# A change to a kernel

A Trainium2 kernel in raw Bass. Each change is traced through the code before it is run; then its result is given, and at the end why.

## The inputs

From the reference program:

~~~python
kernel_name = 'mk_decoder_preln_d4_seqx_r8_42da43'
~~~

The reference program's inputs, by name, type and shape:

~~~text
x: float32 [128, 64, 128]
ctx_1024: float32 [128, 64, 128]
mask_Bx1xSxS2_bf0: bool [128, 1, 64, 64]
L0_attn_Wq: float32 [128, 128]
L0_attn_Wk: float32 [128, 128]
L0_attn_Wv: float32 [128, 128]
L0_attn_Wo: float32 [128, 128]
L0_attn_bo: float32 [128]
L0_attn_Aq: float32 [16, 128]
L0_attn_Bq: float32 [128, 16]
L0_attn_Ak: float32 [16, 128]
L0_attn_Bk: float32 [128, 16]
L0_attn_Av: float32 [16, 128]
L0_attn_Bv: float32 [128, 16]
L0_attn_Ao: float32 [16, 128]
L0_attn_Bo: float32 [128, 16]
L0_xattn_w_q: float32 [128, 128]
L0_xattn_b_q: float32 [128]
L0_xattn_w_k: float32 [128, 128]
L0_xattn_b_k: float32 [128]
L0_xattn_w_v: float32 [128, 128]
L0_xattn_b_v: float32 [128]
L0_xattn_w_o: float32 [128, 128]
L0_xattn_b_o: float32 [128]
L0_ffn_gate_weight: float32 [64, 128]
L0_ffn_e_bias: float32 [64]
L0_ffn_w1: float32 [64, 64, 128]
L0_ffn_w2: float32 [64, 128, 64]
L0_ffn_w3: float32 [64, 64, 128]
L0_ffn_shared_gate: float32 [128, 128]
L0_ffn_shared_up: float32 [128, 128]
L0_ffn_shared_down: float32 [128, 128]
L1_attn_qkv_w: float32 [384, 128]
L1_attn_qkv_b: float32 [384]
L1_attn_proj_w: float32 [128, 128]
L1_attn_proj_b: float32 [128]
L1_attn_rel_pos_emb: float32 [255, 128]
L1_xattn_Wq: float32 [128, 128]
L1_xattn_bq: float32 [128]
L1_xattn_Wk: float32 [128, 128]
L1_xattn_bk: float32 [128]
L1_xattn_Wv: float32 [128, 128]
L1_xattn_bv: float32 [128]
L1_xattn_gamma: float32 [128]
L1_xattn_beta: float32 [128]
L1_ffn_w_gate: float32 [512, 128]
L1_ffn_w_up: float32 [512, 128]
L1_ffn_w_down: float32 [128, 512]
L2_attn_wq: float32 [128, 128]
L2_attn_wk: float32 [32, 128]
L2_attn_wv: float32 [32, 128]
L2_attn_wo: float32 [128, 128]
L2_xattn_wq: float32 [128, 128]
L2_xattn_wk: float32 [128, 128]
L2_xattn_wv: float32 [128, 128]
L2_xattn_wo: float32 [128, 128]
L2_xattn_bo: float32 [128]
L2_ffn_gate_w: float32 [16, 128]
L2_ffn_up_w: float32 [16, 512, 128]
L2_ffn_up_b: float32 [16, 512]
L2_ffn_gw: float32 [16, 512, 128]
L2_ffn_gb: float32 [16, 512]
L2_ffn_down_w: float32 [16, 128, 512]
L2_ffn_down_b: float32 [16, 128]
L2_ffn_sh_gate_w: float32 [256, 128]
L2_ffn_sh_up_w: float32 [256, 128]
L2_ffn_sh_down_w: float32 [128, 256]
L3_attn_Wq: float32 [128, 128]
L3_attn_bq: float32 [128]
L3_attn_Wk: float32 [8, 128]
L3_attn_Wv: float32 [8, 128]
L3_attn_bv: float32 [8]
L3_attn_Wo: float32 [128, 128]
L3_attn_bo: float32 [128]
L3_xattn_wq_w: float32 [128, 128]
L3_xattn_wq_b: float32 [128]
L3_xattn_wk_w: float32 [128, 128]
L3_xattn_wk_b: float32 [128]
L3_xattn_wv_w: float32 [128, 128]
L3_xattn_wv_b: float32 [128]
L3_xattn_wo_w: float32 [128, 128]
L3_xattn_wo_b: float32 [128]
L3_xattn_ln_g: float32 [128]
L3_xattn_ln_b: float32 [128]
L3_ffn_Wq: float32 [128, 128]
L3_ffn_Wk: float32 [128, 128]
L3_ffn_Wv: float32 [128, 128]
L3_ffn_Wo: float32 [128, 128]
L3_ffn_g1: float32 [128]
L3_ffn_b1: float32 [128]
L3_ffn_g2: float32 [128]
L3_ffn_b2: float32 [128]
L3_ffn_Wg: float32 [128, 8]
L3_ffn_W1: float32 [8, 128, 64]
L3_ffn_W2: float32 [8, 64, 128]
~~~

## The kernel

This version passes the check below. Parts that the changes do not touch are left out, as marked.

~~~python
from contextlib import ExitStack, contextmanager
import numpy as np
import concourse.bass as bass
from concourse import mybir
F32 = mybir.dt.float32
U8 = mybir.dt.uint8
U32 = mybir.dt.uint32
I32 = mybir.dt.int32
BF16 = mybir.dt.bfloat16
ALU = mybir.AluOpType
ACT = mybir.ActivationFunctionType
AX = mybir.AxisListType
P = 128
D = 128
S = 64
B = 128
T = B * S
TILES = T // P
QUADS = TILES // 4
QW = 4 * P
# ... lines 21 to 50 left out
def lasting_semaphores(k, new):
# ... lines 52 to 59 left out
    k.f_xn = new("f_xn")
    k.f_xT_psum = new("f_xT_psum")
    k.f_xT = new("f_xT")
# ... lines 63 to 85 left out
    k.b_xq_done = new("b_xq_done")
    k.b_xr_done = new("b_xr_done")
    k.b_pause_h = new("b_pause_h")
    k.b_pause_x = new("b_pause_x")
    k.f_neg = new("f_neg")
    k.f_nmr = new("f_nmr")
    k.b_scaled = new("b_scaled")
    k.b_down = new("b_down")
    k.b_hscaled = new("b_hscaled")
    k.b_res = new("b_res")
    k.b_gate = new("b_gate")
    k.b_xT = new("b_xT")
    k.b_hT = new("b_hT")
    k.bit_loaded = new("bit_loaded")
def dense_moe_semaphores(k, new):
    k.m_chain = new("m_chain")
    k.m_gate = new("m_gate")
    k.m_less = new("m_less")
    k.m_exp = new("m_exp")
    k.m_hidden = new("m_hidden")
    k.m_hT_psum = new("m_hT_psum")
    k.m_h_done = new("m_h_done")
    k.m_held = new("m_held")
    k.m_down = new("m_down")
    k.m_res = new("m_res")
    k.m_hT = new("m_hT")
def routed_semaphores(k, new):
    k.x_out_ready = [new("x_out0"), new("x_out1")]
    k.w_out_ready = [new("w_out0"), new("w_out1")]
    k.score_ready = new("score_ready")
    k.f_neg = new("f_neg")
    k.f_nmr = new("f_nmr")
    k.sig_ready = new("sig_ready")
    k.down_ready = new("down_ready")
    k.gated_ready = new("gated_ready")
    k.up_ready = new("up_ready")
    k.hidden_ready = new("hidden_ready")
    k.res_ready = new("res_ready")
    k.gate_ready = new("gate_ready")
    k.logit_ready = new("logit_ready")
    k.spill_ready = new("spill_ready")
    k.zero_ready = new("zero_ready")
    k.counts_out = new("counts_out")
    k.row64_ready = new("row64_ready")
    k.cum_ready = [new("cum0"), new("cum1")]
    k.step_done = new("step_done")
    k.cols_done = new("cols_done")
    k.shift_done = new("shift_done")
    k.ends_le = new("ends_le")
    k.row_psum = new("row_psum")
    k.row_cmp = new("row_cmp")
    k.row_tile = new("row_tile")
    k.row_sum = new("row_sum")
    k.tokenchain_ready = new("tokenchain_ready")
    k.reload_ready = new("reload_ready")
    k.pause_gather = new("pause_gather")
    k.pause_add = new("pause_add")
def small_experts_semaphores(k, new):
    k.r_chain = new("r_chain")
    k.r_group = new("r_group")
    k.r_selected = new("r_selected")
    k.r_w_raw = new("r_w_raw")
    k.r_cum = new("r_cum")
    k.r_cum_psum = new("r_cum_psum")
    k.e_y = new("e_y")
    k.e_index = new("e_index")
    k.e_xT_psum = new("e_xT_psum")
    k.e_col = new("e_col")
    k.e_scaled = new("e_scaled")
    k.e_added = new("e_added")
    k.e_sindex = new("e_sindex")
    k.e_sig = new("e_sig")
    k.e_gated = new("e_gated")
    k.e_h3 = new("e_h3")
    k.e_hid = new("e_hid")
    k.e_xT = new("e_xT")
    k.e_h1 = new("e_h1")
    k.e_w_ready = [new(f"e_w{b}") for b in range(4)]
    k.e_x_ready = [new(f"e_x{b}") for b in range(4)]
def large_experts_semaphores(k, new):
# ... lines 166 to 171 stand in the diff
    k.c_psum = new("c_psum")
    k.c_chain2 = new("c_chain2")
    k.c_total = new("c_total")
    k.g_biased = new("g_biased")
    k.g_index = new("g_index")
    k.g_xT_psum = new("g_xT_psum")
    k.g_col = new("g_col")
    k.g_scaled = new("g_scaled")
    k.g_added = [new("g_added0"), new("g_added1")]
    k.g_sindex = new("g_sindex")
    k.g_y = new("g_y")
    k.g_silu = new("g_silu")
    k.g_up = new("g_up")
    k.g_hid = new("g_hid")
    k.g_xT = new("g_xT")
    k.g_gate = new("g_gate")
    k.g_w_ready = [new("g_w0"), new("g_w1")]
    k.g_x_ready = [new("g_x0"), new("g_x1")]
class Kernel:
    pass
@contextmanager
def phase(k, *makers):
    handles = []
    k.phases += 1
    def new(name):
        handles.append(k.nc.alloc_semaphore(name=f"{name}_phase{k.phases}"))
        return handles[-1]
    for semaphores in makers:
        semaphores(k, new)
    yield
    k.nc.clear_and_free_semaphores(handles)
    k.nc.all_engine_barrier()
def tile_pipeline(eng, step, depth, count=TILES, unroll=2):
    lead = -(-depth // unroll) * unroll
    rounds = count // unroll
    for it in range(lead):
        step(it, it % unroll, count)
    with eng.Fori(lead // unroll, rounds) as group:
        for u in range(unroll):
            step(unroll * group + u, u, None)
    for it in range(unroll * rounds, count + depth - 1):
        step(it, it % unroll, count)
def ends_free(it, par):
    return it - par + 2
def active(it, back, ends):
    return ends is None or 0 <= it - back < ends
def positive(value):
    return not isinstance(value, int) or value > 0
NB = 3
CHAINS = [["L0_attn", "L0_xattn"], ["L1_attn", "L1_xattn"], ["L2_attn", "L2_xattn"], ["L3_attn", "L3_xattn", "L3_ffn"]]
def signals(name):
    names = ["mv_part", "mean_done", "mv_done", "var_done", "rstd_done", "nmr_done", "xn_done", "kT_done", "xT_done",
             "kblock_done", "first_rows", "s2_psum", "exp_done", "v_done", "o_psum", "on_done"]
    if name in CROSS:
        names += ["ctx_loaded", "loads_passed"]
    if name != "L1_xattn":
        names += ["oT_done", "y_read"]
    if name != "L3_xattn":
        names += ["low_rows", "s1_psum", "mT_done", "max_raw", "max_rest", "max_done", "inv_done"]
    if name in OUT_BIAS or name in POST_NORM:
        names += ["bias_done"]
    if name in POST_NORM:
        names += ["held_done", "post_mv_part", "post_mean_done", "post_mv_done", "post_var_done", "post_rstd_done",
                  "post_nmr_done", "post_scaled", "post_gained", "post_done"]
    if name == "L1_xattn":
        names += ["guard_pause", "v_raw", "v_high_done", "v_low_done", "guard_done", "max_guarded", "sum_done", "z_stored", "z_loaded",
                  "post_sum"]
    if name == "L3_xattn":
        names += ["mask_done"]
    if name == "L3_ffn":
        names += ["pre_mv_part", "pre_mv_done", "pre_var_done", "pre_rstd_done", "pre_held"]
    return names
PRENORM = 2
def depth_of(name):
    return {"L1_xattn": 12, "L3_xattn": 10}.get(name, 8)
def mix_back(name):
    return 6 if name == "L1_xattn" else 5
def post_back(name):
    return {"L1_xattn": 9, "L3_xattn": 7}[name]
def upto(it, back, ends, count=TILES):
# ... lines 252 to 320 left out
        for it in range(at, self.total + (depth or depth_of(self.names[-1])) - 1):
            step(it, it % NB)
def after(eng, c, signal, it, back, each=1):
# ... lines 324 to 331 left out
def moment(name, signal, it, back, later=0):
# ... lines 333 to 372 left out
        tile_pipeline(sp, step, depth_of(name), unroll=NB)
# ... lines 374 to 376 left out
def attention_pool(k, pool, c):
    nc = k.nc
    def step(it, par):
# ... lines 380 to 446 left out
        if norm is not None:
            name, xt = norm.name, stream_of(k, norm.name)[:, norm.columns()]
            after(pool, c, "held_done" if name == "L1_xattn" else "xn_done", it, 1)
            if name in POST_NORM:
                kept = k.held[:, norm.columns()]
# ... lines 452 to 459 left out
def stream_of(k, name):
    return k.held if name == "L3_ffn" else k.x
# ... lines 462 to 474 left out
def attention_pe(k, pe, c):
# ... lines 476 to 479 left out
    def add_rows(part, bank, keys, bk):
        if part.name == "L1_attn":
            pick, table = k.ident, (k.relposT if keys else k.relpos)[:, 512 * bk:512 * bk + 512]
# ... lines 483 to 522 left out
    def mix(part, buf, hh):
        for u in range(2):
            h = 8 * u + hh
            at = head_pos(h // GH, h % GH)
            for b in range(2):
                r = 1 - b if part.softmax and u else b
                rows = slice(S * r, S * r + S)
                mm = nc.tensor.matmul(k.ps_o[S * b:S * b + S, u, S * hh:S * hh + S],
                                      k.probT[rows, buf, at:at + S],
# ... lines 532 to 534 left out
    def step(it, par):
# ... lines 536 to 543 left out
        mm = None
# ... lines 545 to 557 left out
        if turn is not None:
            after(pe, c, "on_done", it, 6)
            mm = nc.tensor.transpose(k.ps_oT, k.o[:, b6, :], k.ident)
        if mm is not None:
            mm.then_inc(c.yv_psum, 1)
        mm = None
# ... lines 564 to 585 left out
        if norm is not None:
            after(pe, c, "xn_done", it, 1)
            mm = nc.tensor.transpose(k.ps_xT, k.xn[:, b1, :], k.ident)
# ... lines 589 to 634 left out
def attention_act(k, act, c):
    nc = k.nc
    def step(it, par):
# ... lines 638 to 642 left out
        if turn is not None:
# ... lines 644 to 647 left out
            nc.scalar.activation(k.oT[:, b6, :], k.ps_oT, ACT.Copy).then_inc(turn.did["oT_done"], 1)
        if value is not None and value.name not in VALUE_BIAS:
# ... lines 650 to 652 left out
            nc.scalar.activation(values(k, b3), heads_of(k.ps_v), ACT.Copy).then_inc(value.did["v_done"], 1)
        if norm is not None or project is not None or soft is not None:
            act.wait_ge(c.front_psum, c.fronts(it))
        if soft is not None:
            nc.scalar.activation(k.mT[:, b4, :], k.ps_mT, ACT.Copy).then_inc(soft.did["mT_done"], 1)
        if norm is not None:
# ... lines 659 to 663 left out
            else:
                if not norm.cross:
                    nc.scalar.activation(k.xnT[:, b1, P:P + S], k.ps_xT[:, 0:S], ACT.Copy)
                nc.scalar.activation(k.xnT[:, b1, 0:P], k.ps_xT, ACT.Copy).then_inc(norm.did["xT_done"], 1)
        if project is not None:
# ... lines 669 to 671 left out
            else:
                nc.scalar.activation(k.qT[:, b2, :], k.ps_q, ACT.Copy)
# ... lines 674 to 676 left out
            else:
                nc.scalar.activation(k.kT[:, b2, :], k.ps_k, ACT.Copy).then_inc(project.did["kT_done"], 1)
        if start is not None:
# ... lines 680 to 684 left out
            if start.name == "L1_xattn":
                nc.scalar.activation(k.held[:, start.columns()], k.x[:, start.columns()], ACT.Identity,
                                     scale=k.rstd[:, par, 0:1], bias=k.nmr[:, par, 0:1]).then_inc(start.did["held_done"], 1)
        if plain is not None:
            after(act, c, "o_psum", it, 5)
            nc.scalar.activation(k.o[:, b5, :].rearrange("p (u h d) -> p u h d", u=2, d=HD),
                                 mixed(k)[:, :, :, 0:HD], ACT.Copy).then_inc(plain.did["on_done"], 1)
# ... lines 692 to 697 left out
        if soft is not None:
            after(act, c, "s2_psum", it, 4)
            nc.scalar.activation(k.probT[:, b4, :], k.s2.rearrange("p c n -> p (c n)"), ACT.Exp).then_inc(
                soft.did["guard_done" if soft.name == "L1_xattn" else "exp_done"], 1)
    c.run(act, step)
def attention_dve(k, dve, c):
    nc = k.nc
    def post_sums(part, back, it, par):
        name, buf = part.name, (par - back) % NB
        post, kept = k.post[:, buf, :], k.held[:, part.columns()]
# ... lines 708 to 723 left out
    def joint_sums(start, part, back, it, par):
# ... lines 725 to 728 left out
        nc.vector.tensor_tensor(post, k.z[:, par, :], k.held[:, part.columns()], ALU.add).then_inc(part.did["post_sum"], 1)
# ... lines 730 to 753 left out
    def step(it, par):
# ... lines 755 to 762 left out
        if early is not None:
            buf = (par + PRENORM - 1) % NB
            after(dve, c, "pre_rstd_done", it, 1 - PRENORM)
            nc.vector.tensor_scalar(k.held[:, early.columns()], k.x[:, early.columns()], k.pre[:, buf, 0:1],
# ... lines 767 to 781 left out
        if value is not None and value.name in VALUE_BIAS:
# ... lines 783 to 815 left out
        if guard is not None:
            after(dve, c, "guard_done", it, 5)
            nc.vector.tensor_scalar(k.probT[:, b5, :], k.probT[:, b5, :], 0.0, None,
# ... lines 819 to 850 left out
        if plain is not None:
# ... lines 852 to 857 left out
            nc.vector.tensor_tensor(k.probT[:, b4, :].rearrange("p (h s) -> p h s", h=HEADS),
# ... lines 859 to 889 left out
        self.before, self.length, self.passed = tile * length, length, 0
# ... lines 891 to 897 left out
def bitlinear_weights(k, ps):
    nc = k.nc
    with nc.Block() as block:
# ... lines 901 to 904 left out
        def _(dve):
# ... lines 906 to 911 left out
            nc.vector.tensor_copy(k.ident_bf[:, :], k.ident).then_inc(k.bw_sum, 1)
# ... lines 913 to 948 left out
def quad_moments(k, dve, m, stream, it, par):
    nc, g = k.nc, m * TILES + 4 * it
    if positive(it - 1):
        dve.wait_ge(k.f_xn, g - 4)
# ... lines 953 to 958 left out
def bitlinear_pass(k, ps, m):
# ... lines 960 to 968 left out
    with nc.Block() as block:
# ... lines 970 to 993 left out
        def _(dve):
            def step(it, par, ends):
# ... lines 996 to 1004 left out
                if active(it, 1, ends):
# ... lines 1006 to 1008 left out
                    dve.wait_ge(k.f_xn, m * TILES + 4 * t + 4)
# ... lines 1010 to 1046 left out
        def _(pe):
# ... lines 1048 to 1063 left out
            def step(it, par, ends):
# ... lines 1065 to 1084 left out
                if active(it, 1, ends):
# ... lines 1086 to 1089 left out
                    for q in range(4):
                        mm = nc.tensor.transpose(ps[:, 4, 0:QW // 2].bitcast(BF16)[:, q * P:(q + 1) * P],
# ... lines 1092 to 1095 left out
        def _(act):
            def step(it, par, ends):
# ... lines 1098 to 1113 left out
                if active(it, 3, ends):
                    t = it - 3
                    for q in range(4):
# ... lines 1117 to 1119 left out
                        nc.scalar.activation(k.b_hqT[:, q, :], ps[:, [5, 7][q % 2], 0:INNER // 2].bitcast(BF16),
                                             ACT.Copy).then_inc(k.b_hT, 1)
                if active(it, 0, ends):
# ... lines 1123 to 1125 left out
                    nc.scalar.activation(k.pause_act[:, 0:1], k.eps[:, 0:1], ACT.Copy)
                    for q in range(4):
                        nc.scalar.activation(k.b_xn[:, par, q * P:(q + 1) * P], k.x[:, bass.ds((4 * it + q) * P, P)],
                                             ACT.Identity, scale=k.q_rstd[:, par, q:q + 1],
                                             bias=k.q_nmr[:, par, q:q + 1]).then_inc(k.f_xn, 1)
                if active(it, 1, ends):
# ... lines 1132 to 1135 left out
                    nc.scalar.activation(k.b_xqT[:, b, :], ps[:, 4, 0:QW // 2].bitcast(BF16), ACT.Copy).then_inc(k.b_xT, 1)
# ... lines 1137 to 1139 left out
def dense_moe_pass(k, ps, m):
    nc = k.nc
    GL = 15
    front = k.tf(m) * TILES
    def hT_bank(q):
        return ps[:, 4 + q % 2, :]
    with nc.Block() as block:
        @block.sync
        def _(sp):
            def step(it, par, ends):
                if active(it, 2, ends):
                    t = it - 2
                    sp.wait_ge(k.m_res, t + 1)
                    sp.dma_start(k.d["out"][bass.ds(t * QW, QW), :].rearrange("(q p) c -> p q c", p=P),
                                 k.x[:, bass.ds(t * QW, QW)].rearrange("p (q c) -> p q c", q=4)).then_inc(k.stored, 16)
# ... lines 1155 to 1163 left out
        def _(dve):
# ... lines 1165 to 1207 left out
            def step(it, par, ends):
                if active(it, 0, ends):
                    quad_stats(k, dve, m, k.held, it, par)
                if active(it, 0, ends):
                    if positive(front + 4 * it - 4):
                        dve.wait_ge(k.f_xT_psum, front + 4 * it - 4)
                    quad_norm(k, dve, m, k.held, it, par, k.q_xn[:, par, :])
# ... lines 1215 to 1226 left out
                if active(it, 2, ends):
                    t = it - 2
                    xt = k.x[:, bass.ds(t * QW, QW)]
                    nc.vector.tensor_tensor(xt, xt, k.held[:, bass.ds(t * QW, QW)], ALU.add).then_inc(k.m_held, 1)
# ... lines 1231 to 1235 left out
        def _(pe):
            def transposes(t, q):
# ... lines 1238 to 1240 left out
                for c in range(4):
                    mm = nc.tensor.transpose(hT_bank(q)[:, c * P:(c + 1) * P], k.m_h[q][:, c * P:(c + 1) * P], k.ident)
# ... lines 1243 to 1251 left out
            def step(it, par, ends):
                if active(it, 1, ends):
                    t, b = it - 1, 1 - par
                    pe.wait_ge(k.f_xT, front + 4 * t + 4)
                    for q in range(4):
                        mm = nc.tensor.matmul(ps[:, 7, ME * q:ME * (q + 1)], k.q_xnT[:, b, q * P:(q + 1) * P],
                                              k.moe_gate[:, :], start=True, stop=True)
                    mm.then_inc(k.m_gate, 1)
                    for q in range(4):
                        if positive(4 * t + q - 3):
                            pe.wait_ge(k.m_h_done, 4 * t + q - 3)
                        nc.tensor.matmul(ps[:, q, :], k.q_xnT[:, b, q * P:(q + 1) * P], k.moe_w1[:, :], start=True,
                                         stop=True).then_inc(k.m_hidden, 1)
                if active(it, 0, ends):
                    pe.wait_ge(k.f_xn, m * TILES + 4 * it + 4)
                    if positive(front + 4 * it):
                        pe.wait_ge(k.f_xT, front + 4 * it)
                    if positive(GL * (it - 1) + 1):
                        pe.wait_ge(k.m_chain, GL * (it - 1) + 1)
                    for q in range(4):
                        mm = nc.tensor.transpose(ps[:, 7, q * P:(q + 1) * P], k.q_xn[:, par, q * P:(q + 1) * P], k.ident)
                    mm.then_inc(k.f_xT_psum, 4)
# ... lines 1274 to 1282 left out
        def _(act):
            def step(it, par, ends):
# ... lines 1285 to 1288 left out
                if active(it, 0, ends):
                    act.wait_ge(k.f_xT_psum, front + 4 * it + 4)
                    if positive(4 * (it - 1)):
                        act.wait_ge(k.m_hidden, 4 * (it - 1))
                    nc.scalar.activation(k.q_xnT[:, par, :], ps[:, 7, :], ACT.Identity, scale=k.norm_cols[:, 2:3],
                                         bias=k.norm_cols[:, 3:4]).then_inc(k.f_xT, 4)
                if active(it, 2, ends):
                    t = it - 2
                    for q in range(4):
# ... lines 1298 to 1300 left out
                        nc.scalar.activation(k.m_hTs[q], hT_bank(q), ACT.Copy).then_inc(k.m_hT, 1)
            tile_pipeline(act, step, 3, count=QUADS)
class Routed:
    def __init__(self, name, experts, blocks, shared, scratch):
        self.name = name
        self.E = experts
# ... lines 1307 to 1311 left out
def quad_stats(k, dve, m, stream, it, par):
    nc, g = k.nc, m * TILES + 4 * it
    if positive(g - 4):
        dve.wait_ge(k.f_xn, g - 4)
# ... lines 1316 to 1324 left out
def quad_pool(k, pool, m, it, par):
    nc, g = k.nc, m * TILES + 4 * it
    pool.wait_ge(k.f_var, g + 4)
    if positive(g - 4):
        pool.wait_ge(k.f_xn, g - 4)
    nc.gpsimd.tensor_tensor(k.q_rstd[:, par, :], k.q_vareps[:, par, :], k.half_power[:, 0:1].broadcast_to([P, 4]),
                            ALU.pow).then_inc(k.f_rstd, 4)
def quad_norm(k, dve, m, stream, it, par, out):
    nc, g = k.nc, m * TILES + 4 * it
    dve.wait_ge(k.f_rstd, g + 4)
    for q in range(4):
        nc.vector.tensor_scalar(out[:, q * P:(q + 1) * P], stream[:, bass.ds((4 * it + q) * P, P)],
                                k.q_meanvar[:, par, q, 0:1], k.q_rstd[:, par, q:q + 1], ALU.subtract,
                                ALU.mult).then_inc(k.f_xn, 1)
def route_pass(k, ps, m, r):
    nc = k.nc
    E = r.E
    CL = 56
    GL = 1
    front = k.tf(m) * TILES
# ... lines 1345 to 1347 left out
    with nc.Block() as block:
        @block.gpsimd
        def _(pool):
# ... lines 1351 to 1366 left out
            def groups(t, b):
                pool.wait_ge(k.score_ready, t + 1)
                if positive(t - 1):
                    pool.wait_ge(k.r_chain, CL * (t - 1))
                nc.gpsimd.tensor_tensor(by_tile(k.r_sfc2[:, b, :]), by_tile(k.r_score[:, b, :]),
                                        k.e_bias[:, :].rearrange("p (o e) -> p o e", o=1).broadcast_to([P, 4, E]),
                                        ALU.add).then_inc(k.r_group, 1)
            def weigh(t, b):
                pool.wait_ge(k.r_selected, t + 1)
                if positive(8 * (t - b)):
                    pool.wait_ge(k.w_out_ready[b], 8 * (t - b))
                nc.gpsimd.tensor_tensor(k.r_w[:, b, :], k.r_score[:, b, :], k.r_sel[:, b, :],
# ... lines 1379 to 1388 left out
        def _(sp):
            def step(it, par, ends):
                if active(it, 1, ends):
                    t, b = it - 1, 1 - par
                    rows = r.table[bass.ds(4 * t * P, 4 * P), :].rearrange("(q p) c -> p q c", p=P)
                    sp.wait_ge(k.f_xn, m * TILES + 4 * t + 4)
                    sp.dma_start(rows[:, :, 0:D], k.q_xn[:, b, :].rearrange("p (q c) -> p q c", q=4)
                                 ).then_inc(k.x_out_ready[b], 16)
                if active(it, 2, ends):
# ... lines 1398 to 1400 left out
                    sp.dma_start(rows[:, :, D:D + E], k.r_w[:, b, 0:4 * E].rearrange("p (q e) -> p q e", q=4)
                                 ).then_inc(k.w_out_ready[b], 16)
                if active(it, 3, ends):
                    sp.wait_ge(k.res_ready, it - 2)
                    sp.dma_start(k.x_dram[bass.ds((it - 3) * QW, QW), :].rearrange("(q p) c -> p q c", p=P),
                                 k.x[:, bass.ds((it - 3) * QW, QW)].rearrange("p (q c) -> p q c", q=4)
# ... lines 1407 to 1409 left out
            for b in range(2):
                sp.wait_ge(k.x_out_ready[b], 8 * QUADS)
                sp.wait_ge(k.w_out_ready[b], 8 * QUADS)
        @block.vector
        def _(dve):
            nc.vector.memset(k.r_carry[:, :], 0.0).then_inc(k.r_cum, 1)
            def stats(it, par):
                g = m * TILES + 4 * it
                if positive(it - 1):
                    dve.wait_ge(k.f_xn, g - 4)
# ... lines 1420 to 1430 left out
            def residual(t):
                dve.wait_ge(k.down_ready, t + 1)
                xt = k.x[:, bass.ds(t * QW, QW)]
                nc.vector.tensor_tensor(xt, xt, ps[:, 6, :], ALU.add).then_inc(k.res_ready, 1)
            def route(t, b):
# ... lines 1436 to 1473 left out
                for q in range(4):
                    nc.vector.max(k.r_top[:, 8 * q:8 * q + 8], sfc[:, E * q:E * (q + 1)]).then_inc(k.r_chain, 1)
# ... lines 1476 to 1478 left out
                for q in range(4):
                    nc.vector.match_replace(left[:, E * q:E * (q + 1)], k.r_top[:, 8 * q:8 * q + 8],
                                            sfc[:, E * q:E * (q + 1)], LOWEST).then_inc(k.r_chain, 1)
# ... lines 1482 to 1494 left out
                nc.vector.scalar_tensor_tensor(by_tile(w), by_tile(w), ROUTE_SCALE,
                                               k.r_sum[:, 4:8].rearrange("p (q o) -> p q o", o=1).broadcast_to([P, 4, E]),
# ... lines 1497 to 1507 left out
        def _(pe):
            def step(it, par, ends):
                if active(it, 1, ends):
                    t, b = it - 1, 1 - par
                    xT = k.q_xnT[:, b, :]
                    pe.wait_ge(k.f_xT, front + 4 * t + 4)
                    if positive(t):
                        pe.wait_ge(k.score_ready, t)
                    for q in range(4):
                        mm = nc.tensor.matmul(ps[:, 4, E * q:E * (q + 1)], xT[:, q * P:(q + 1) * P], k.router[r.name][:, :],
                                              start=True, stop=True)
                    mm.then_inc(k.logit_ready, 1)
                if active(it, 3, ends):
                    t, b = it - 3, 1 - par
                    pe.wait_ge(k.r_selected, t + 1)
                    pe.wait_ge(k.r_cum, 2 * t + 1)
                    for q in range(4):
                        mm = nc.tensor.matmul(ps[0:E, 5, q * P:QW], k.r_sel[:, b, E * q:E * (q + 1)],
                                              k.consts[:, C_UPPER:C_UPPER + QW - q * P], start=q == 0, stop=q == 3,
                                              skip_group_check=True)
                    mm.then_inc(k.r_cum_psum, 1)
                if active(it, 0, ends):
                    pe.wait_ge(k.f_xn, m * TILES + 4 * it + 4)
                    if positive(front + 4 * it):
                        pe.wait_ge(k.f_xT, front + 4 * it)
                    for q in range(4):
                        mm = nc.tensor.transpose(ps[:, 7, q * P:(q + 1) * P], k.q_xn[:, par, q * P:(q + 1) * P], k.ident)
                    mm.then_inc(k.f_xT_psum, 4)
                if active(it, 2, ends):
                    t, b = it - 2, par
                    pe.wait_ge(k.hidden_ready, t + 1)
                    if positive(t):
                        pe.wait_ge(k.res_ready, t)
                    for q in range(4):
                        mm = nc.tensor.matmul(ps[:, 6, q * P:(q + 1) * P], hidden[:, b, q * P:(q + 1) * P],
                                              k.sh_down[r.name][:, 0, :], start=True, stop=True)
                    mm.then_inc(k.down_ready, 1)
                if active(it, 1, ends):
                    t = it - 1
                    if positive(t):
                        pe.wait_ge(k.sig_ready, t)
                    nc.tensor.matmul(ps[:, 0, :], k.sh_gate[r.name][:, 0:P], xT, start=True, stop=True).then_inc(k.gate_ready, 1)
                    if positive(t):
                        pe.wait_ge(k.hidden_ready, t)
                    nc.tensor.matmul(ps[:, 2, :], k.sh_up[r.name][:, 0:P], xT, start=True, stop=True).then_inc(k.up_ready, 1)
            tile_pipeline(pe, step, 4, count=QUADS)
        @block.scalar
        def _(act):
            def step(it, par, ends):
                if active(it, 0, ends):
                    act.wait_ge(k.f_nmr, it + 1)
                    if positive(8 * (it - par)):
                        act.wait_ge(k.x_out_ready[par], 8 * (it - par))
                    if positive(front + 4 * it - 4):
                        act.wait_ge(k.f_xT_psum, front + 4 * it - 4)
                    nc.scalar.activation(k.pause_act[:, 0:1], k.eps[:, 0:1], ACT.Copy)
                    for q in range(4):
                        nc.scalar.activation(k.q_xn[:, par, q * P:(q + 1) * P], k.x[:, bass.ds((4 * it + q) * P, P)],
                                             ACT.Identity, scale=k.q_rstd[:, par, q:q + 1],
                                             bias=k.q_nmr[:, par, q:q + 1]).then_inc(k.f_xn, 1)
                if active(it, 1, ends):
                    t, b = it - 1, 1 - par
                    act.wait_ge(k.logit_ready, t + 1)
                    if positive(t - 1):
                        act.wait_ge(k.r_w_raw, t - 1)
                    nc.scalar.activation(k.r_score[:, b, 0:4 * E], ps[:, 4, 0:4 * E], ACT.Sigmoid).then_inc(k.score_ready, 1)
                if active(it, 3, ends):
                    t = it - 3
                    act.wait_ge(k.r_cum_psum, t + 1)
                    act.wait_ge(k.r_cum, 2 * t + 1)
                    nc.scalar.activation(k.held[0:E, bass.ds(t * QW, QW)], ps[0:E, 5, :], ACT.Identity,
                                         bias=k.r_carry[0:E, 0:1]).then_inc(k.r_cum, 1)
                    act.wait_ge(k.r_cum, 2 * t + 2)
                    nc.scalar.activation(k.r_carry[0:E, 0:1], ps[0:E, 5, QW - 1:QW], ACT.Identity,
                                         bias=k.r_carry[0:E, 0:1]).then_inc(k.r_cum, 1)
                if active(it, 0, ends):
                    act.wait_ge(k.f_xT_psum, front + 4 * it + 4)
                    if positive(it - 1):
                        act.wait_ge(k.up_ready, it - 1)
                    nc.scalar.activation(k.q_xnT[:, par, :], ps[:, 7, :], ACT.Copy).then_inc(k.f_xT, 4)
                if active(it, 1, ends):
                    t, b = it - 1, 1 - par
                    act.wait_ge(k.gate_ready, t + 1)
                    if positive(t - 1):
                        act.wait_ge(k.down_ready, t - 1)
                    nc.scalar.activation(hidden[:, b, :], ps[:, 0, :], ACT.Silu).then_inc(k.sig_ready, 1)
            tile_pipeline(act, step, 4, count=QUADS)
def score_pass(k, ps, m, r):
# ... lines 1596 to 1602 stand in the diff
            def step(it, par, ends):
                if active(it, 0, ends):
                    quad_scale(k, pool, m, it, par)
            tile_pipeline(pool, step, 3, count=QUADS)
        @block.sync
        def _(sp):
            def step(it, par, ends):
                if active(it, 1, ends):
                    t, b = it - 1, 1 - par
                    rows = r.table[bass.ds(4 * t * P, 4 * P), :].rearrange("(q p) c -> p q c", p=P)
# ... lines 1613 to 1623 stand in the diff
            tile_pipeline(sp, step, 3, count=QUADS)
            for b in range(2):
                sp.wait_ge(k.x_out_ready[b], 8 * QUADS)
                sp.wait_ge(k.w_out_ready[b], 8 * QUADS)
                sp.wait_ge(k.s_out_ready[b], 8 * QUADS)
# ... lines 1629 to 1681 stand in the diff
                        act.wait_ge(k.x_out_ready[par], 8 * (it - par))
                    if positive(it - 1):
                        act.wait_ge(k.f_xT_psum, front + 4 * it - 4)
                    nc.scalar.activation(k.pause_act[:, 0:1], k.eps[:, 0:1], ACT.Copy)
                    for q in range(4):
# ... lines 1687 to 1695 stand in the diff
    W = T // 8
    FC = r.FC
    CC = 7
    cap = float(r.NB * P)
    score, work, work2, cum = k.prob[:, 0, :], k.prob[:, 1, :], k.probT[:, 0, :], k.probT[:, 1, :]
    chunk, earlier = k.consts[:, C_CHUNK:C_CHUNK + P], k.consts[:, C_EARLIER:C_EARLIER + P]
    hidden = [h[:, 0:FC * QW].rearrange("p (c n) -> p c n", c=FC) for h in (k.relpos, k.relposT)]
    with nc.Block() as block:
        @block.sync
        def _(sp):
            sp.dma_start(score, k.score_dram.rearrange("e (c n) -> (e c) n", c=8)).then_inc(k.c_io, 16)
            def step(it, par, ends):
                if active(it, 2, ends):
                    t = it - 2
                    sp.wait_ge(k.res_ready, t + 1)
                    sp.dma_start(k.x_dram[bass.ds(t * QW, QW), :].rearrange("(q p) c -> p q c", p=P),
                                 k.x[:, bass.ds(t * QW, QW)].rearrange("p (q c) -> p q c", q=4)
                                 ).then_inc(k.spill_ready, 16)
            tile_pipeline(sp, step, 3, count=QUADS)
            sp.wait_ge(k.c_io, 16)
            sp.wait_ge(k.spill_ready, 16 * QUADS)
        @block.gpsimd
        def _(pool):
            nc.gpsimd.memset(k.c_thr[:, 0, :], 0.0).then_inc(k.c_zero, 1)
        @block.vector
        def _(dve):
            dve.wait_ge(k.c_zero, 1)
            dve.wait_ge(k.c_io, 16)
            thr, cand, reached, best = k.c_thr[:, 0, :], k.c_cand[:, :], k.c_reached[:, :], k.c_best[:, :]
            def step(it, par, ends):
                if active(it, 0, ends):
                    count = Count(it, CC)
                    nc.vector.tensor_tensor(cand.bitcast(I32), thr.bitcast(I32).broadcast_to([P, 3]),
                                            k.bits[:, bass.ds(3 * it, 3)], ALU.bitwise_or).then_inc(k.c_chain, 1)
                    dve.wait_ge(k.c_chain, count.next())
                    for j in range(3):
                        nc.vector.tensor_scalar(k.c_work[:, j, :], score, cand[:, j:j + 1], None, ALU.is_ge, ALU.add,
                                                accum_out=k.c_count[:, j:j + 1]).then_inc(k.c_chain, 1)
                        counted = count.next()
                    dve.wait_ge(k.c_chain, counted)
                if active(it, 1, ends):
                    t, b = it - 1, 1 - par
                    dve.wait_ge(k.sig_ready, t + 1)
                    dve.wait_ge(k.up_ready, t + 1)
                    nc.vector.tensor_tensor(hidden[b], hidden[b], ps[:, 3:3 + FC, :], ALU.mult).then_inc(k.hidden_ready, 1)
                if active(it, 2, ends):
                    t = it - 2
                    dve.wait_ge(k.down_ready, t + 1)
                    xt = k.x[:, bass.ds(t * QW, QW)]
                    nc.vector.tensor_tensor(xt, xt, ps[:, 5, :], ALU.add).then_inc(k.res_ready, 1)
                if active(it, 0, ends):
                    dve.wait_ge(k.c_psum, it + 1)
                    nc.vector.scalar_tensor_tensor(reached, ps[:, 0, 0:3], cap, cand, ALU.is_ge,
                                                   ALU.mult).then_inc(k.c_chain, 1)
                    dve.wait_ge(k.c_chain, count.next())
                    nc.vector.tensor_reduce(best, reached, AX.X, ALU.max).then_inc(k.c_chain, 1)
                    dve.wait_ge(k.c_chain, count.next())
                    nc.vector.tensor_tensor(thr, thr, best, ALU.max).then_inc(k.c_chain, 1)
                    dve.wait_ge(k.c_chain, count.next())
                    assert count.passed == CC
            tile_pipeline(dve, step, 3, count=QUADS)
            count = Count(0, 99)
            nc.vector.tensor_scalar(work, score, thr, None, ALU.is_gt, ALU.add, accum_out=k.c_count[:, 3:4]).then_inc(k.c_chain2, 1)
            dve.wait_ge(k.c_chain2, count.next())
            nc.vector.tensor_scalar(work2, score, thr, None, ALU.is_equal, ALU.add, accum_out=k.c_count[:, 4:5]).then_inc(k.c_chain2, 1)
            dve.wait_ge(k.c_chain2, count.next())
            nc.vector.tensor_tensor_scan(cum, work2, work2, 0.0, ALU.add, ALU.max).then_inc(k.c_chain2, 1)
            dve.wait_ge(k.c_chain2, count.next())
            dve.wait_ge(k.c_psum, QUADS + 2)
            nc.vector.tensor_scalar(k.c_count[:, 5:6], ps[:, 0, 4:5], -cap, None, ALU.add).then_inc(k.c_chain2, 1)
            dve.wait_ge(k.c_chain2, count.next())
            nc.vector.tensor_tensor(k.c_count[:, 6:7], k.c_count[:, 5:6], ps[:, 0, 5:6], ALU.add).then_inc(k.c_chain2, 1)
            dve.wait_ge(k.c_chain2, count.next())
            nc.vector.tensor_scalar(cum, cum, k.c_count[:, 6:7], 0.0, ALU.add, ALU.is_le).then_inc(k.c_chain2, 1)
            dve.wait_ge(k.c_chain2, count.next())
            nc.vector.tensor_tensor(work2, work2, cum, ALU.mult).then_inc(k.c_chain2, 1)
            dve.wait_ge(k.c_chain2, count.next())
            nc.vector.tensor_tensor(work, work, work2, ALU.add).then_inc(k.c_chain2, 1)
            dve.wait_ge(k.c_chain2, count.next())
            nc.vector.tensor_tensor_scan(cum, work, work, 0.0, ALU.add, ALU.max).then_inc(k.c_chain2, 1)
# ... lines 1776 to 1781 left out
        def _(pe):
            def step(it, par, ends):
                if active(it, 0, ends):
                    pe.wait_ge(k.c_chain, CC * it + 4)
                    nc.tensor.matmul(ps[:, 0, 0:3], chunk, k.c_count[:, 0:3], start=True, stop=True).then_inc(k.c_psum, 1)
                    xT = k.held[:, bass.ds(it * QW, QW)]
# ... lines 1788 to 1824 left out
def find_slots(k, ps, r):
    nc = k.nc
    E, NB = r.E, r.NB
    ROWS = TILES + 1
    CW = E * P
    half = min(E, 32)
    halves = [(e, e + half) for e in range(0, E, half)]
    if NB == 1:
        counts = k.held[0:E, :]
        here, ahead = k.x[:, 0:CW], k.held[:, 0:CW]
        wide = k.held[:, 0:2 * half * P].bitcast(BF16)
        steps = [k.probT[:, 0:2, :].rearrange("p b n -> p (b n)").bitcast(BF16), wide[:, 0:half * P]]
        after = [k.prob[:, :, :].rearrange("p b n -> p (b n)").bitcast(BF16), wide[:, half * P:2 * half * P]]
        after = [a[:, 0:half * P] for a in after]
        steps = [a[:, 0:half * P] for a in steps]
    else:
        counts = k.probT[:, 1, :]
        here, ahead = k.x[:, 0:CW], k.x[:, CW:2 * CW]
        steps = [k.prob[:, 0, :].bitcast(BF16)[:, 0:CW]]
        after = [k.held[:, :].bitcast(BF16)[:, 0:CW * NB]]
    parts = E if NB == 1 else P
    by_head = [a.rearrange("p (e t) -> p e t", t=P) for a in (here, ahead)]
    steps = [a.rearrange("p (e t) -> p e t", t=P) for a in steps]
    after = [a.rearrange("p (e b t) -> p e b t", b=NB, t=P) for a in after]
# ... lines 1849 to 1851 left out
    with nc.Block() as block:
        @block.sync
        def _(sp):
            rows = k.cum_dram[0:E * TILES, :].rearrange("(p n) t -> p (n t)", p=parts)
# ... lines 1856 to 1862 left out
            tiles = k.cum_dram[0:E * TILES, :].rearrange("(e n) t -> n e t", n=TILES)
# ... lines 1864 to 1900 left out
        def _(act):
            for g in range(len(groups)):
# ... lines 1903 to 1906 left out
                nc.scalar.activation(k.row_le[:, g % 2, :, P - 1:P], bank[:, :, P - 1:P], ACT.Copy).then_inc(k.row_tile, 1)
        @block.vector
        def _(dve):
# ... lines 1910 to 1933 left out
            for i, (first, last) in enumerate(halves):
# ... lines 1935 to 1938 left out
                if NB > 1:
                    for b in range(NB):
                        nc.vector.tensor_scalar(k.slot_ends[0:ROWS, 0:E, b:b + 1], by_head[0][0:ROWS, 0:E, P - 1:P],
# ... lines 1942 to 1957 left out
def small_experts(k, ps, r):
    nc = k.nc
    E, F = r.E, 64
# ... lines 1961 to 1973 left out
    with nc.Block() as block:
        @block.sync
        def _(sp):
# ... lines 1977 to 1983 left out
            tile_pipeline(sp, step, 5, count=E, unroll=4)
        @block.gpsimd
        def _(pool):
# ... lines 1987 to 2008 left out
            tile_pipeline(pool, step, 5, count=E, unroll=4)
            pool.wait_ge(k.e_added, 16 * E)
        @block.vector
        def _(dve):
# ... lines 2013 to 2041 left out
            tile_pipeline(dve, step, 5, count=E, unroll=4)
        @block.tensor
        def _(pe):
            def step(it, u, ends):
                par = u % 2
                if active(it, 3, ends):
# ... lines 2048 to 2051 left out
                    nc.tensor.transpose(ps[:, 4, 0:P], xe[:, v, 0:D], k.ident).then_inc(k.e_xT_psum, 1)
# ... lines 2053 to 2066 left out
            tile_pipeline(pe, step, 5, count=E, unroll=4)
        @block.scalar
        def _(act):
            def step(it, u, ends):
                par = u % 2
                if active(it, 3, ends):
# ... lines 2073 to 2076 left out
                    nc.scalar.activation(xeT[:, b, :], ps[:, 4, 0:P], ACT.Copy).then_inc(k.e_xT, 1)
# ... lines 2078 to 2080 left out
                    nc.scalar.activation(sig[:, b, :], ps[0:F, 0, 0:P], ACT.Sigmoid).then_inc(k.e_sig, 1)
            tile_pipeline(act, step, 5, count=E, unroll=4)
def large_experts(k, ps, r):
# ... lines 2084 to 2087 left out
    steps = r.E * r.NB * P // H
    w = k.held[:, 0:2 * WC].rearrange("p (b n) -> p b n", b=2)
    hid = k.held[:, 2 * WC:2 * WC + 2 * NC * H].rearrange("p (b c n) -> p b c n", b=2, c=NC)
# ... lines 2091 to 2099 left out
    with nc.Block() as block:
# ... lines 2101 to 2183 left out
        def _(pe):
            def step(it, u, ends):
                par = u % 2
                if active(it, 2, ends):
# ... lines 2188 to 2192 left out
                    for q in range(4):
                        mm = nc.tensor.transpose(ps[:, 4, q * P:(q + 1) * P], xg[:, b, q, 0:D], k.ident)
# ... lines 2195 to 2219 left out
        def _(act):
            def step(it, u, ends):
                par = u % 2
                if active(it, 2, ends):
# ... lines 2224 to 2228 left out
                    nc.scalar.activation(xgT[:, b, :], ps[:, 4, :], ACT.Copy).then_inc(k.g_xT, 1)
# ... lines 2230 to 2249 left out
def background_loads(k, sp, d, routed, stages):
# ... lines 2251 to 2258 left out
    for name in routed:
        loads += [(k.sh_gate[name][:, :], d[f"sh_gate_{name}"]), (k.sh_up[name][:, :], d[f"sh_up_{name}"]),
                  (k.sh_down[name][:, :, :], d[f"sh_down_{name}"]), (k.router[name][:, :], d[f"router_{name}"])]
# ... lines 2262 to 2267 left out
def build(nc, d, stages):
    k = Kernel()
    k.nc, k.d, k.phases, k.x_loads = nc, d, 0, 0
    with ExitStack() as ctx:
# ... lines 2272 to 2276 left out
        k.held = sb("held", [P, TILES * D])
# ... lines 2278 to 2303 left out
        k.prob = sb("prob", [P, 2, HEADS * S])
        k.probT = sb("probT", [P, NB, HEADS * S])
# ... lines 2306 to 2327 left out
        k.bit_raw = k.held[:, 0:3 * INNER].rearrange("p (w n) -> p w n", w=3)
# ... lines 2329 to 2341 left out
        k.b_h = k.held[:, 0:8 * INNER].rearrange("p (b q n) -> p b q n", b=2, q=4)
        k.magic = sb("magic", [P, 1])
        k.wide = k.probT[:, 0:2, :]
        k.halves = k.kblock[:, 0:2, :, :].rearrange("p b c n -> p b (c n)")
        k.b_xn = k.probT[:, 0:2, 0:QW]
        k.b_xq = k.probT[:, 0:2, QW:QW + QW // 2].bitcast(BF16)
        k.b_xqT = k.probT[:, 0:2, QW + QW // 2:2 * QW].bitcast(BF16)
        k.b_hq = k.held[:, 8 * INNER:12 * INNER].bitcast(BF16).rearrange("p (b q n) -> p b q n", b=2, q=4)
# ... lines 2350 to 2359 left out
        k.m_h = [k.relpos[:, 0:QW], k.relpos[:, QW:2 * QW], kb[:, 0, :], kb[:, 1, :]]
        k.m_hTs = [k.probT[:, b, h * QW:(h + 1) * QW] for b in range(2) for h in range(2)]
# ... lines 2362 to 2365 left out
        k.router = {"L0_ffn": sb("router0", [P, 64]), "L2_ffn": sb("router2", [P, 16])}
        k.bits = sb("bits", [P, 3 * QUADS], I32)
        k.r_score = sb("r_score", [P, 2, 256])
# ... lines 2369 to 2391 left out
        k.q_xn = k.prob[:, :, 0:QW]
        k.q_xnT = k.prob[:, :, QW:2 * QW]
# ... lines 2394 to 2398 left out
        k.row_le = k.probT[:, 2, :].rearrange("p (b u t) -> p b u t", b=2, u=4)
# ... lines 2400 to 2415 left out
        k.score_dram = dram("score_dram", (16, T))
# ... lines 2417 to 2423 left out
        ps = ctx.enter_context(nc.psum_tensor("ps", [P, 8, 512], F32))
        k.ident = k.consts[:, C_ID:C_ID + P]
# ... lines 2426 to 2439 left out
        with nc.Block() as block:
# ... lines 2441 to 2465 left out
            def _(pe):
# ... lines 2467 to 2471 left out
                for a in range(4):
                    nc.tensor.transpose(ps[0:HEADS, 1, a * P:(a + 1) * P], k.rel_table[:, a, :],
                                        k.ident).then_inc(k.rel_psum, 1)
            @block.scalar
            def _(act):
                act.wait_ge(k.rel_psum, 4)
                nc.scalar.activation(k.rel_tableT[:, :], ps[0:HEADS, 1, 0:4 * P], ACT.Copy).then_inc(k.rel_T, 1)
            @block.vector
            def _(dve):
# ... lines 2481 to 2494 left out
                nc.vector.tensor_copy(k.ident_bf[:, :], k.ident).then_inc(k.lora_done, 1)
# ... lines 2496 to 2550 left out
def constants():
# ... lines 2552 to 2569 left out
    c[:, C_UPPER + P:C_UPPER + QW] = 1.0
# ... lines 2571 to 2651 left out
~~~

## The check

Each version is built for the chip and then run in the instruction-level simulator with its race detector on. The run must end, and the outputs must be finite and agree with the reference within bounds. A version can fail by a data race, a semaphore race, a deadlock, NaN or inf, wrong values, a read of memory that it has not written, or a refusal by the build. The simulator fills memory that was never written with NaN and refuses most reads of bytes that still belong to an earlier tile. The race detector takes semaphore waits and drains, with what follows from them, as order. Queue order serves between TensorE's matmuls and transposes, except in the row-tile case below; on another engine it does not order a compute instruction's write after an earlier compute instruction's read, whatever the distance. It also counts as data races, when nothing orders them, two engines on one PSUM bank and 32-partition quadrant, reads included; two matmuls from different row tiles of one tiling mode into one bank and quadrant; and two Pool instructions in which different Q7 cores both read or both write the same 16 partitions, the cores being counted from each operand's start partition. A wait on an engine's compute instruction covers its earlier compute instructions. Most reads of SBUF or PSUM bytes last written under another tensor's name are refused, padding included.

## Change 1, to the kernel above

~~~diff
--- before.py
+++ after.py
@@ -166,6 +166,7 @@
     k.s_out_ready = [new("s_out0"), new("s_out1")]
     k.r_scoreT = new("r_scoreT")
     k.r_logitT = new("r_logitT")
+    k.xT_held = new("xT_held")
     k.c_io = new("c_io")
     k.c_zero = new("c_zero")
     k.c_chain = new("c_chain")
@@ -1596,7 +1597,7 @@
     nc = k.nc
     E = r.E
     front = k.tf(m) * TILES
-    scoreT = k.prob[0:E, :, QW:2 * QW]
+    scoreT = k.probT[0:E, :, 0:QW]
     with nc.Block() as block:
         @block.gpsimd
         def _(pool):
@@ -1613,11 +1614,11 @@
                     sp.wait_ge(k.f_xn, m * TILES + 4 * t + 4)
                     sp.dma_start(rows[:, :, 0:D], k.q_xn[:, b, :].rearrange("p (q c) -> p q c", q=4)
                                  ).then_inc(k.x_out_ready[b], 16)
-                    sp.wait_ge(k.r_scoreT, t + 1)
-                    sp.dma_start(k.score_dram[:, bass.ds(t * QW, QW)], scoreT[:, b, :]).then_inc(k.s_out_ready[b], 16)
                 if active(it, 2, ends):
                     t, b = it - 2, par
                     rows = r.table[bass.ds(4 * t * P, 4 * P), :].rearrange("(q p) c -> p q c", p=P)
+                    sp.wait_ge(k.r_scoreT, t + 1)
+                    sp.dma_start(k.score_dram[:, bass.ds(t * QW, QW)], scoreT[:, b, :]).then_inc(k.s_out_ready[b], 16)
                     sp.wait_ge(k.score_ready, t + 1)
                     sp.dma_start(rows[:, :, D:D + E], k.r_score[:, b, 0:4 * E].rearrange("p (q e) -> p q e", q=4)
                                  ).then_inc(k.w_out_ready[b], 16)
@@ -1629,53 +1630,48 @@
         @block.vector
         def _(dve):
             def step(it, par, ends):
-                if active(it, 2, ends):
-                    t, b = it - 2, par
-                    dve.wait_ge(k.logit_ready, t + 1)
-                    if positive(8 * (t - b)):
-                        dve.wait_ge(k.w_out_ready[b], 8 * (t - b))
-                    nc.vector.tensor_copy(k.r_score[:, b, 0:4 * E], ps[:, b, 0:4 * E]).then_inc(k.score_ready, 1)
                 if active(it, 0, ends):
                     quad_moments(k, dve, m, k.x, it, par)
+                if active(it, 1, ends):
+                    t, b = it - 1, 1 - par
+                    dve.wait_ge(k.f_xT, front + 4 * t + 4)
+                    nc.vector.tensor_copy(k.held[:, bass.ds(t * QW, QW)], k.q_xnT[:, b, :]).then_inc(k.xT_held, 1)
             tile_pipeline(dve, step, 3, count=QUADS)
         @block.tensor
         def _(pe):
             def step(it, par, ends):
+                if active(it, 1, ends):
+                    t, b = it - 1, 1 - par
+                    pe.wait_ge(k.f_xn, m * TILES + 4 * t + 4)
+                    if positive(t - 1):
+                        pe.wait_ge(k.f_xT, front + 4 * t - 4)
+                    for q in range(4):
+                        mm = nc.tensor.transpose(ps[:, 6 + b, q * P:(q + 1) * P], k.q_xn[:, b, q * P:(q + 1) * P], k.ident)
+                    mm.then_inc(k.f_xT_psum, 4)
                 if active(it, 2, ends):
                     t, b = it - 2, par
-                    pe.wait_ge(k.r_scoreT, t + 1)
-                    if positive(t - 1):
-                        pe.wait_ge(k.score_ready, t - 1)
-                    for q in range(4):
-                        mm = nc.tensor.matmul(ps[:, b, E * q:E * (q + 1)], scoreT[:, b, q * P:(q + 1) * P], k.ident[0:E, 0:E],
-                                              start=True, stop=True)
-                    mm.then_inc(k.logit_ready, 1)
-                if active(it, 1, ends):
-                    t, b = it - 1, 1 - par
                     pe.wait_ge(k.f_xT, front + 4 * t + 4)
                     if positive(t - 1):
                         pe.wait_ge(k.r_scoreT, t - 1)
-                    nc.tensor.matmul(ps[0:E, 2 + b, :], k.router[r.name][:, :], k.held[:, bass.ds(t * QW, QW)], start=True,
+                    nc.tensor.matmul(ps[0:E, 2 + b, :], k.router[r.name][:, :], k.q_xnT[:, b, :], start=True,
                                      stop=True).then_inc(k.r_logitT, 1)
-                if active(it, 0, ends):
-                    pe.wait_ge(k.f_xn, m * TILES + 4 * it + 4)
-                    if positive(it - 1):
-                        pe.wait_ge(k.f_xT, front + 4 * it - 4)
-                    for q in range(4):
-                        mm = nc.tensor.transpose(ps[:, 6 + par, q * P:(q + 1) * P], k.q_xn[:, par, q * P:(q + 1) * P], k.ident)
-                    mm.then_inc(k.f_xT_psum, 4)
+                    if positive(t - 1):
+                        pe.wait_ge(k.score_ready, t - 1)
+                    for q in range(4):
+                        mm = nc.tensor.matmul(ps[:, b, E * q:E * (q + 1)], k.q_xnT[:, b, q * P:(q + 1) * P],
+                                              k.router[r.name][:, :], start=True, stop=True)
+                    mm.then_inc(k.logit_ready, 1)
             tile_pipeline(pe, step, 3, count=QUADS)
         @block.scalar
         def _(act):
             def step(it, par, ends):
                 if active(it, 1, ends):
                     t, b = it - 1, 1 - par
-                    act.wait_ge(k.r_logitT, t + 1)
-                    if positive(8 * (t - b)):
-                        act.wait_ge(k.s_out_ready[b], 8 * (t - b))
+                    act.wait_ge(k.f_xT_psum, front + 4 * t + 4)
                     if positive(t - 1):
                         act.wait_ge(k.logit_ready, t - 1)
-                    nc.scalar.activation(scoreT[:, b, :], ps[0:E, 2 + b, :], ACT.Sigmoid).then_inc(k.r_scoreT, 1)
+                        act.wait_ge(k.xT_held, t - 1)
+                    nc.scalar.activation(k.q_xnT[:, b, :], ps[:, 6 + b, :], ACT.Copy).then_inc(k.f_xT, 4)
                 if active(it, 0, ends):
                     act.wait_ge(k.f_nmr, it + 1)
                     if positive(8 * (it - par)):
@@ -1687,9 +1683,16 @@
                         nc.scalar.activation(k.q_xn[:, par, q * P:(q + 1) * P], k.x[:, bass.ds((4 * it + q) * P, P)],
                                              ACT.Identity, scale=k.q_rstd[:, par, q:q + 1],
                                              bias=k.q_nmr[:, par, q:q + 1]).then_inc(k.f_xn, 1)
-                if active(it, 0, ends):
-                    act.wait_ge(k.f_xT_psum, front + 4 * it + 4)
-                    nc.scalar.activation(k.held[:, bass.ds(it * QW, QW)], ps[:, 6 + par, :], ACT.Copy).then_inc(k.f_xT, 4)
+                if active(it, 2, ends):
+                    t, b = it - 2, par
+                    act.wait_ge(k.r_logitT, t + 1)
+                    if positive(8 * (t - b)):
+                        act.wait_ge(k.s_out_ready[b], 8 * (t - b))
+                    nc.scalar.activation(scoreT[:, b, :], ps[0:E, 2 + b, :], ACT.Sigmoid).then_inc(k.r_scoreT, 1)
+                    act.wait_ge(k.logit_ready, t + 1)
+                    if positive(8 * (t - b)):
+                        act.wait_ge(k.w_out_ready[b], 8 * (t - b))
+                    nc.scalar.activation(k.r_score[:, b, 0:4 * E], ps[:, b, 0:4 * E], ACT.Sigmoid).then_inc(k.score_ready, 1)
             tile_pipeline(act, step, 3, count=QUADS)
 def choose_tokens(k, ps, r):
     nc = k.nc
~~~

### Trace

1. Hunks in the diff's order.
- `large_experts_semaphores`: adds `k.xT_held`.
- `scoreT` moves from `k.prob[0:E, :, QW:2 * QW]` to `k.probT[0:E, :, 0:QW]`.
- SP: the `score_dram` DMA moves from stage 1 to stage 2.
- DVE: the PSUM copy into `r_score` goes; a stage-1 copy `q_xnT` to `held` comes, incrementing `xT_held`.
- PE: transposes move to stage 1 (banks 6+b). Both router products run at stage 2 (banks 2+b and b), reading `q_xnT`; logits come straight from the router instead of from transposed scores.
- ACT: stage 1 copies banks 6+b into `q_xnT`; stage 0 keeps the normalisation; stage 2 does two sigmoids, into `scoreT` and `r_score`.

2. Shapes. T=8192, TILES=64, QUADS=16, QW=512. The names `q_xn = prob[:, :, 0:QW]` and `q_xnT = prob[:, :, QW:2 * QW]` are disjoint. The old `scoreT` lay over `q_xnT`, which is now live, but the new one lies in `probT`, whose first free axis holds 3 and is indexed 0 and 1. Router L2 is [128,16], so E=16. First product: lhsT [128,16], rhs [128,512], output [16,512] in one 2 KiB bank. Second: lhsT [128,128], rhs [128,16], output [128,16] at columns 16q, filling 0:64. ACT reads exactly 0:4E. No byte is read unwritten.

3. Do the new logits mean the same thing? Before, `r_score` was the transpose of sigmoid(router.T @ xT). Now it is sigmoid(xT.T @ router), token-major: the same values apart from rounding in the sum. Selection reads only `score_dram`, and `r_score` goes only to the table. Each of the four matmuls has `start=True` at disjoint columns. By the Trainium skill's page PSUM — Partial Sum Buffer, that flag clears bits and not data, and no group accumulates afterwards. The values stand.

4. Is `q_xnT[b]` overwritten while still read? Its readers for quad t-2 are the two PE products and the DVE copy. ACT stage 1 for t waits `logit_ready >= t-1` and `xT_held >= t-1`. For t=2 both need 1, which is quad 0. `logit_ready` sits on the last logit matmul, later on PE than the `r_logitT` product, so a wait on it covers both. For t=0 and 1 no earlier user exists in the block. Mid-run t=7 needs 6, quads 0 to 5, slot 1's last reader being quad 5. Last t=15 needs 14, quads 0 to 13. Closed by those two waits.

5. Reads of `q_xnT[b]` after its write: PE and DVE both wait `f_xT >= front + 4 * t + 4`, and ACT adds 4 per quad. t=0 gives front+4, t=15 gives front+64. The total per pass stays 64, so later `front` values hold, and `f_xT_psum` also stays at 64.

6. `q_xn` slots. ACT stage 0 at it=2 overwrites slot 0. It waits `f_xT_psum >= front + 4`, meaning quad 0 transposed, and `x_out_ready[0] >= 16`, meaning quad 0's DMA landed. The transposes being a step later does not alter the index the wait names. PE waits `f_xn >= m*TILES + 4t + 4` before reading.

7. PSUM banks.
- Banks 6+b: PE for t waits `f_xT >= front + 4t - 4`, which is ACT's copy of quad t-2.
- Banks 2+b: PE waits `r_scoreT >= t-1`, the sigmoid of quad t-2.
- Banks b: PE waits `score_ready >= t-1`, likewise.
- ACT reads wait `f_xT_psum`, `r_logitT >= t+1` and `logit_ready >= t+1`.

DVE no longer touches PSUM in the printed code, so PE and ACT are the only pair. Both products contract over 128 partitions, so no differing row tiles arise. No collision is left.

8. Output buffers. ACT writes `scoreT[b]` at t=2 after `s_out_ready[0] >= 16`, and `r_score[b]` after `w_out_ready[0] >= 16`. At t=15, b=1, both ask for 112, seven DMAs of that slot. SP issues each DMA after `r_scoreT >= t+1` or `score_ready >= t+1`. Two DMAs on one semaphore are never in flight together, since the next needs an ACT write that waited for the previous. The final SP waits of 128 per slot match 8 DMAs of 16.

9. Could the new stage order deadlock? Trips by hand:
- it=0: DVE moments 0, Pool scale, ACT norm 0.
- it=1: PE transposes 0 needing `f_xn` 0. ACT copies 0, then needs `f_nmr` 2, which follows DVE moments 1. DVE issues those before waiting on `f_xT` of quad 0, so no cycle forms.
- it=2: PE transposes 1, then products 0 after `f_xT` of quad 0, made at ACT it=1. ACT copies 1, norms 2 (`f_nmr` 3 from DVE moments 2, behind DVE's copy of quad 0, available), then sigmoids 0.
- it=3: ACT copy of quad 2 needs `logit_ready` 1 and `xT_held` 1, both from trip 2 or earlier.
- General it: every awaited event belongs to an earlier trip, or to the same trip through DVE moments, Pool scale, ACT norm, or through PE transposes, ACT copy, PE products, ACT sigmoids. SP's `s_out` for quad t needs only that trip's sigmoid, while ACT reuse comes two trips later.
- Tail it=16: PE transposes 15, products 14. it=17: products 15, sigmoids 15, DMAs 15. Depth 3 covers stage 2, and `Fori(2, 8)` covers it=4 to 15.

10. `held` changes its writer from ACT to DVE. No printed line of this block still reads it. `choose_tokens` reads it on PE in a later `nc.Block`. Does anything order that? The passing block likewise leaves PE's reads of `q_xn` in `prob` to the block boundary before SP's DMA refills `prob[:, 0, :]`, with no semaphore in SP's lines covering them. That boundary must therefore order all engines, and it covers the DVE writes and the last `xT_held` increments before the phase clear.

11. Stats and legality. The unprinted body of `quad_scale` and part of `quad_moments` are unchanged; the printed guard `f_xn >= g-4` still protects the stats of quad it-2, and the removed DVE waits concerned only `r_score`. The DVE copy is fp32 SBUF to SBUF with one input; the ACT copy and sigmoids read PSUM and write SBUF. All are legal. `xT_held` adds one semaphore in the maker that also supplies `r_scoreT`.

12. Weighing: no fault appears. The riskiest new access is ACT overwriting `q_xnT[:, b, :]` while PE and DVE may still read it, closed by `act.wait_ge(k.logit_ready, t - 1)` and `act.wait_ge(k.xT_held, t - 1)`. The remaining doubt is in unprinted uses of `probT` or the semaphore total. The forecast is a pass.

Verdict before the run: it passes the check (chance of passing: 92 in 100).

### Result

The version passed the check.

## Why change 1 passed

A near version failed with a data race:

~~~text
RaceCondition: Single-core race (core 0)
WRITE(prob) without proper synchronization with prior op READ(prob) which is PE instruction #48819, but this WRITE is only synchronized with PE instructions through #48818.
Prior Instruction I-22820 :  PE Matmult out=[dt.float32@ps_set:[[4096, 128], [1, 16]]] in=[dt.float32@router2_set:[[16, 128], [1, 16]], dt.float32@prob_set+512:[[2048, 128], [1, 128]]] start_tensor_calc=True stop_tensor_calc=True tile_size=(128, 128) tile_position=(0, 0) 
[cut]
~~~

From that version to this one:

~~~diff
--- before.py
+++ after.py
@@ -1598,5 +1598,5 @@
     E = r.E
     front = k.tf(m) * TILES
-    scoreT = k.prob[0:E, :, QW:2 * QW]
+    scoreT = k.probT[0:E, :, 0:QW]
     with nc.Block() as block:
         @block.gpsimd
~~~

The change keeps `q_xnT = prob[:, :, QW:2 * QW]` alive through stage 2, where PE reads slot b twice: the product that increments `r_logitT`, then four logit matmuls that increment `logit_ready`. Of PE's work on quad t, ACT's sigmoid into `scoreT[:, b, :]` waits only for `r_logitT >= t + 1`, so the four later matmuls may still be reading. This is safe because `scoreT = k.probT[0:E, :, 0:QW]` shares no bytes with `q_xnT`.

The near version differs in that line alone. It kept `k.prob[0:E, :, QW:2 * QW]`, which is partitions 0 to 15 of `q_xnT`. Its message names a PE read of `router2` and of `prob` at offset 512, 128 columns, with a [128, 16] output: slot 0, q=0, the first logit matmul, #48819. The write is ordered only through #48818, likely the `r_logitT` product just before it. The printed part of the message does not name the writer. The two versions differ only in where `scoreT` lies, and the sigmoid is the only instruction that writes through `scoreT`, so it is that sigmoid. The deciding rule, from the check and the message, is that a wait on an engine's compute instruction covers that instruction and the engine's earlier compute instructions, not later ones.

Reuse of `q_xnT` itself is guarded by ACT's waits on `logit_ready` and `xT_held`, both at `t - 1`.

On a chip. No chip run of this version is shown, and a pass in the simulator leaves that open.

The trace in hindsight. Step 2 decided it, by noting that the old `scoreT` lay over the now live `q_xnT`; step 4 closed reuse of the slots.

Step 10 is false in "with no semaphore in SP's lines covering them". In the passing kernel SP waits `score_ready >= t + 1`, 16 at the last quad. DVE raised it after `logit_ready` 16, and PE raised that after its transposes, so the reads of `q_xn` are covered. The inference that the block boundary must order everything therefore lacks its ground. For `held` the printed lines suffice: `choose_tokens` has PE wait on `c_chain`, which DVE raises after its earlier copies.

Step 12 left open unprinted uses of `probT` and the semaphore total; the pass settles both for the check.

To carry over. When a change lengthens the life of a buffer, list every name that aliases its bytes. For each write through an alias, check that its waits cover every reader, not only the first of several matmuls reading that slot.
